# A change to a kernel

A Trainium2 kernel in raw Bass. Each change is traced through the code before it is run; then its result is given, and at the end why.

## The inputs

From the reference program:

~~~python
kernel_name = 'mk_gnn_resnorm_d2_gnn_r8_ab39b9'
~~~

The reference program's inputs, by name, type and shape:

~~~text
x: float32 [1024, 512]
src: int32 [16384]
dst: int32 [16384]
edge_weight: float32 [16384]
L0_gnn_W_gcn: float32 [2, 512, 512]
L0_gnn_b_gcn: float32 [2, 512]
L0_gnn_W_mlp: float32 [2, 512, 512]
L0_gnn_b_mlp: float32 [2, 512]
L1_gnn_W1: float32 [512, 512]
L1_gnn_b1: float32 [512]
L1_gnn_W2: float32 [512, 512]
L1_gnn_b2: float32 [512]
~~~

## The kernel

This version passes the check below. Parts that the changes do not touch are left out, as marked.

~~~python
from contextlib import ExitStack
import concourse.bass as bass
from concourse import mybir
F32 = mybir.dt.float32
F32R = mybir.dt.float32r
BF16 = mybir.dt.bfloat16
I32 = mybir.dt.int32
U8 = mybir.dt.uint8
ALU = mybir.AluOpType
ACT = mybir.ActivationFunctionType
AX = mybir.AxisListType
P = 128
BANK = 512
SLOPE = 0.01
EPS = 1e-5
WINDOW = 12
REGION = 52
PITCH = 64
SLACK = 16
G = 16
R = 2
def gnn_resnorm(nc, x, src, dst, weight, wg, bg, wm, bm, w1, b1, w2, b2, out):
    N, D = x.shape
    E = src.shape[0]
    NB = N // P
    KD = D // P
    CH = E // P
    HALF = NB // 2
    COLS = NB * WINDOW
    NR = -(-(N - WINDOW + 1) // REGION)
    PER = E // N
    assert D == BANK and CH == P and N == 2 * BANK and NB == 8 and KD == 4 and CH * PER == N * PER * CH // N
    STEP = N // CH
    closing = [min(CH - 1, -(-(REGION * (r + 1) + SLACK) // STEP) - 1) for r in range(NR)]
# ... lines 35 to 37 left out
    AHEAD = 5
    LATE_END = NR - 1 - AHEAD
    BOUNDARIES = [(1, 4), (5, 8), (9, 12), (13, 14), (15, 16), (17, 17), (18, 19)]
    assert NR == 20
    BATCHES, b0 = [], 0
# ... lines 43 to 46 left out
    NBATCH = len(BATCHES)
    batch_of = {b: n for n, (b, _) in enumerate(BATCHES)}
    with ExitStack() as ctx:
        start = (nc.sbuf_base + 31) // 32 * 32
        KB = 1024
        ADJ, ATH, B1, B2, WA, WB, SM = (start + k * KB for k in (0, 64, 96, 128, 160, 176, 192))
        SIZES = {F32: 4, F32R: 4, I32: 4, BF16: 2}
        cursor = {}
        def at(name, region, shape, dtype):
            size = SIZES[dtype]
            for n in shape[1:]:
                size *= n
            offset = cursor.get(region, region)
            cursor[region] = offset + (size + 31) // 32 * 32
            return nc.alloc_sbuf_tensor_at(name, shape, dtype, offset=offset)
        def again(region, skip=0):
            cursor[region] = region + skip
        adj = at("adj", ADJ, [P, NB, N], F32)
        cnt = at("cnt", ADJ, [P, NB, N], F32R)
# ... lines 66 to 85 left out
        sel, hot = [], []
        for n, region in enumerate((B1, B1, B2)):
            if n == 2:
                again(B2, 16 * KB)
# ... lines 90 to 109 left out
        again(B2, 16 * KB)
        late_ends = at("late_ends", B2, [P, 2, NB, NR - 1 - LATE_END, WINDOW], F32)
        again(B2)
        bias_rows = at("bias_rows", B2, [3, D], F32)
# ... lines 114 to 138 left out
        bg_raw = at("bg_raw", SM, [P, KD], F32)
        bg_parts = at("bg_parts", SM, [P, KD, 2], F32R)
        flags = at("flags", SM, [1, 8], I32)
        off_row = at("off_row", SM, [1, P], I32)
        none = at("none", SM, [P, P], BF16)
        ones3 = at("ones3", SM, [3, P], F32)
        base_row = at("base_row", SM, [1, P], F32)
        step_row = at("step_row", SM, [1, P], F32)
        cursor[SM] -= 12 * P
        bias_bc = at("bias_bc", SM, [P, D], F32)
        deg_acc = at("deg_acc", SM, [P, NB, REGION], F32)
        LAST = len(BOUNDARIES) - 1
        SUMMED = BOUNDARIES[LAST - 1][1] + 1
        LATE = cursor[SM]
        ramp4 = at("ramp4", SM, [P, 4, P], BF16)
        tables = at("tables", SM, [P, 5, CH, R], BF16)
        src_i = at("src_i", SM, [P, P], I32)
        w_e = at("w_e", SM, [P, P], F32)
        dst_f = at("dst_f", SM, [P, P], F32)
        ramp = at("ramp", SM, [P, P], F32)
        dst_i = at("dst_i", SM, [P, P], I32)
        hi_i = at("hi_i", SM, [P, P], I32)
        lo_i = at("lo_i", SM, [P, P], I32)
        hi_f = at("hi_f", SM, [P, P], F32)
        lo_f = at("lo_f", SM, [P, P], F32)
        rel_f = at("rel_f", SM, [P, P], F32)
        col_f = at("col_f", SM, [P, P], F32)
        w_rest = at("w_rest", SM, [P, P], F32)
        assert cursor[SM] <= nc.sbuf_usable_end, (cursor[SM], nc.sbuf_usable_end)
        cursor[SM] = LATE
        tmp = at("tmp", SM, [P, 3, BANK], F32)
        col_scale = at("col_scale", SM, [P, N], F32)
        assert cursor[SM] <= nc.sbuf_usable_end
        cursor[SM] = LATE
        cnt_sums = at("cnt_sums", SM, [P, N], F32)
        used = [0]
        def columns(n):
            used[0] += n
            assert used[0] <= 200
            return small[:, used[0] - n:used[0]]
        deg, dinv, dis, power = columns(8), columns(8), columns(8), columns(8)
        deg_pos, deg_safe, deg1 = columns(8), columns(8), columns(8)
        deg_most, deg_last = columns(8), columns(8)
        bias_t, b1_t = columns(4), columns(4)
        stats, mean_var, rstd, shift = columns(12), columns(4), columns(4), columns(2)
        pidx, base_low, base_high, base = columns(1), columns(1), columns(1), columns(1)
        over_high, over_low, spill, off, off_sum = columns(1), columns(1), columns(1), columns(1), columns(1)
        ones_col = columns(1)
        bounds, jumps, jumped = columns(NR - 1), columns(NR - 1), columns(NR - 1)
        max_row = small[0:1, 199:200]
        psum = ctx.enter_context(nc.psum_tensor("psum", [P, 8, BANK], F32))
        flat_bytes = psum.rearrange("p b n -> p (b n)").bitcast(U8)
        WIDE = (4, 5, 6, 7)
        ring = []
        fillers = {3: [("wgt0", 0, 0, KD)], 10: [("wgt0", 1, 0, KD), ("wgt0", 2, 0, KD)], 15: [("wgt0", 3, 0, KD)],
                   27: [("wc0", 0, 0, KD)], 31: [("wc0", 1, 0, KD), ("prep", 4, 0, KD)], 34: [("wc0", 2, 0, 2)],
                   40: [("wc0", 2, 2, KD), ("wc0", 3, 0, 2)], 47: [("wc0", 3, 2, KD), ("bias0", 0, 0, KD)],
                   53: [("biasb0", 0, 0, KD), ("wgt1", 0, 0, KD), ("wgt1", 1, 0, KD)],
                   60: [("wgt1", 2, 0, KD), ("wgt1", 3, 0, KD)], 66: [("bias1", 0, 0, KD)],
                   73: [("biasb1", 0, 0, KD), ("wc1", 0, 0, 2)], 79: [("wc1", 0, 2, KD)], 86: [("wc1", 1, 0, 2)],
                   92: [("wc1", 1, 2, KD)], 99: [("wc1", 2, 0, 2)], 105: [("wc1", 2, 2, 3)], 112: [("wc1", 2, 3, KD)],
                   CH - 1: [("wc1", 3, 0, KD)]}
        stops = sorted(set(closing) | set(fillers))
        filling = [(name, i) for c in sorted(fillers) for name, i, k0, k1 in fillers[c] if k1 == KD]
        loads = {15: [16], 31: [32], 47: [48, 64], 73: [80], 86: [96], 105: [112]}
        ring += [("prep", 0, 5), ("prep", 1, 6), ("prep", 2, 7), ("prep", 3, 4)]
        n_fill = [0]
        def in_ring(name, i, banks):
            ring.append((name, i, banks[n_fill[0] % len(banks)]))
            n_fill[0] += 1
        for name, i in filling:
            in_ring(name, i, WIDE)
        for j in range(NB):
            in_ring("at", j, WIDE)
        for name, count in (("at_b", NB), ("dinvb", 2), ("g1_b", KD)):
            for i in range(count):
                in_ring(name, i, WIDE)
        ring += [("g1_a", f, f) for f in range(KD)]
        n_fill[0] = 0
        for name, count in (("deg1", 1), ("h1", 2 * KD), ("y1", NB), ("disb", 2), ("h2", NB), ("g2", 2 * KD),
                            ("h3", 2 * KD), ("y3", NB), ("h4", NB)):
            for i in range(count):
                in_ring(name, i, range(8))
        place = {(name, i): b for name, i, b in ring}
        def bank(name, i=0):
            return psum[:, place[(name, i)], :]
        def sets_made(n):
            return 5 * (n + 1)
        def buffer_of(n):
            return max(0, n - 2) % 3
        def first_of(n):
            return BATCHES[n][0] if n < 3 else 0
        ends_of = [b + n - 1 for b, n in BATCHES]
        def batch_is_used(eng, n):
            if ends_of[n] in closing:
                eng.wait_ge(region_done, closing.index(ends_of[n]) + 1)
            else:
                eng.wait_ge(batch_used, sum(1 for c in ends_of[:n + 1] if c not in closing))
        def copies(r):
            return sum(4 if q % 2 else 2 for q in range(r + 1))
        def ends_at(kind, b0, b1):
            if b0 > LATE_END:
                return late_ends[:, kind, :, b0 - LATE_END - 1:b1 - LATE_END, :]
            return bass.AP(tensor=(cnt if kind else adj), offset=REGION * (b0 + AHEAD) + WINDOW,
                           ap=[[NB * N, P], [N, NB], [REGION, b1 + 1 - b0], [1, WINDOW]])
        sem = lambda name: ctx.enter_context(nc.semaphore(name))
        dst_in, src_in, w_in = sem("dst_in"), sem("src_in"), sem("w_in")
# ... lines 246 to 257 left out
        made, batch_used = sem("made"), sem("batch_used")
        region_done, head_added, evacuated = sem("region_done"), sem("head_added"), sem("evacuated")
        summed, deg_summed, deg_made = sem("summed"), sem("deg_summed"), sem("deg_made")
        adj_ready = sem("adj_ready")
        gen_ready, gen_done, gen_added, gen_step = sem("gen_ready"), sem("gen_done"), sem("gen_added"), sem("gen_step")
        gen_turned = sem("gen_turned")
        deg_ready, pow_ready, dinv_ready = sem("deg_ready"), sem("pow_ready"), sem("dinv_ready")
        wm_high_ready, wm_low_ready = sem("wm_high_ready"), sem("wm_low_ready")
        bg_high, bg_split = sem("bg_high"), sem("bg_split")
# ... lines 267 to 286 left out
        def _(sp):
# ... lines 288 to 292 left out
            sp.dma_start(wm_raw[:], wm[0].rearrange(by_k, p=P)).then_inc(wm_in, 16)
            with nc.allow_non_contiguous_dma(reason="bias columns"):
                sp.dma_start(bg_raw[:], bg[0].rearrange("(k p) -> p k", p=P)).then_inc(bg_in, 16)
                sp.dma_start(b1_t, b1.rearrange("(k p) -> p k", p=P)).then_inc(b1_in, 16)
            sp.dma_start(bias_rows[2:3, :], bm[0:1, :]).then_inc(bm_in, 16)
            sp.wait_ge(done["wgt0"], KD)
# ... lines 299 to 319 left out
        def _(pool):
# ... lines 321 to 324 left out
            pool.iota(base_high, [[0, 1]], base=SLACK, channel_multiplier=STEP, **loose).then_inc(consts, 1)
            pool.iota(bounds, [[REGION, NR - 1]], base=REGION, channel_multiplier=0, **loose).then_inc(consts, 1)
            pool.memset(jumps[:, 0::2], float(2 * BANK - REGION)).then_inc(consts, 1)
            pool.memset(jumps[:, 1::2], float(-2 * BANK - REGION)).then_inc(consts, 1)
            pool.iota(ramp4[:], [[0, 4], [1, P]], base=0, channel_multiplier=0, **loose).then_inc(consts, 1)
            pool.memset(none[:], 0.0).then_inc(consts, 1)
# ... lines 331 to 333 left out
            def split_bg(l):
                pool.wait_ge(bg_in, 16 * (l + 1))
                if l == 1:
                    pool.wait_ge(done["bias0"], 1)
                pool.tensor_copy(bg_parts[:, :, 0], bg_raw[:]).then_inc(bg_high, 1)
                pool.wait_ge(bg_high, l + 1)
                pool.tensor_tensor(bg_parts[:, :, 1], bg_raw[:], bg_parts[:, :, 0].bitcast(F32),
                                   ALU.subtract).then_inc(bg_split, 1)
            def to_power(safe, res, count):
                pool.tensor_tensor(res, safe, power[:, 0:count], ALU.pow).then_inc(pow_ready, 1)
            def sum_regions(n):
                pool.wait_ge(head_added, 2 * n + 1)
                region = lambda r: adj[:, :, REGION * r:REGION * (r + 1)]
                for r in range(BOUNDARIES[n - 1][1] + 1 if n else 1, BOUNDARIES[n][1] + 1):
                    if r > 1:
                        pool.wait_ge(summed, r - 1)
                    pool.tensor_tensor(deg_acc[:], region(0) if r == 1 else deg_acc[:], region(r), ALU.add)\
                        .then_inc(summed, 1)
            split_bg(0)
            sum_regions(0)
            split_bg(1)
            for n in range(1, LAST):
                sum_regions(n)
            pool.wait_ge(deg_ready, 1)
            to_power(deg_safe, dinv, NB)
            def add_loops(counts, read):
                diag = bass.AP(tensor=counts, offset=0, ap=[[NB * N, P], [N + P, NB], [1, P]])
                pool.tensor_tensor(diag, diag.bitcast(F32), ident[:].unsqueeze(1).broadcast_to([P, NB, P]),
                                   ALU.add).then_inc(diag_added, 1)
                pool.wait_ge(diag_added, 1)
                pool.tensor_tensor(cnt_sums[:], read[:, 0, :], read[:, 1, :], ALU.add).then_inc(sums_added, 1)
                for h in range(2, NB):
                    pool.wait_ge(sums_added, h - 1)
                    pool.tensor_tensor(cnt_sums[:], cnt_sums[:], read[:, h, :], ALU.add).then_inc(sums_added, 1)
            pool.wait_ge(adj_ready, 1)
            pool.wait_ge(evacuated, copies(NR - 1))
            pool.wait_ge(x_low_made, NB)
            uncovered = pool.value_load(flags[0:1, 0:1], min_val=0, max_val=1)
            with pool.If(uncovered > 0):
                add_loops(cnt_all, cnt_all[:])
            with pool.Else():
                add_loops(cnt, cnt[:].bitcast(F32))
            pool.wait_ge(taken["deg1"], 1)
            to_power(deg1, dis, NB)
            def to_rstd(b, count):
                pool.wait_ge(var_ready, count)
                r = rstd[:, 2 * (b % 2):2 * (b % 2) + 2]
                pool.tensor_tensor(r[:, 1:2], r[:, 0:1], power[:, 0:1], ALU.pow).then_inc(rstd_ready, 1)
# ... lines 382 to 384 left out
            for b in range(NB):
                pool.wait_ge(x1_low_made, NB)
                pool.tensor_tensor(xs[:, b, :], xs[:, b, :], bias_bc[:], ALU.add).then_inc(rested, 1)
            for b in range(NB):
                to_rstd(b, NB + b + 1)
        @block.scalar
        def _(act):
            def copy(dest, source, **kw):
                return act.activation(dest, source, ACT.Copy, **kw)
            act.wait_ge(prep_done, 1)
            copy(tables[:, 0], bank("prep", 0)[:, 0:P].unsqueeze(2).broadcast_to([P, P, R])).then_inc(low_ready, 1)
            act.wait_ge(prep_done, 2)
            copy(tables[:, 2], bank("prep", 1)[:, 0:P].unsqueeze(2).broadcast_to([P, P, R]))\
                .then_inc(first_term_ready, 1)
            act.wait_ge(prep_done, 4)
            copy(tables[:, 1], bank("prep", 3)[:, 0:P].unsqueeze(2).broadcast_to([P, P, R])).then_inc(column_ready, 1)
            act.wait_ge(rest_ready, 1)
            copy(tables[:, 3], w_rest[:].unsqueeze(2).broadcast_to([P, P, R])).then_inc(second_term_ready, 1)
            def split_wm(l, ks):
                act.wait_ge(wm_next_in if l else wm_in, 16)
                if l == 1:
                    act.wait_ge(done["bias0"], 1)
                for k in ks:
                    copy(wm_high[:, k, :], (wm_next if l else wm_raw)[:, k, :]).then_inc(wm_high_ready, 1)
            def evacuate(r):
                d0 = REGION * r
                slot = psum[:, 2 * (r % 2):2 * (r % 2) + 2, :].rearrange("p k (h d) -> p k h d", d=PITCH)
                act.wait_ge(region_done, r + 1)
                if r % 2 == 0:
                    d1 = min(d0 + PITCH, N)
                else:
                    d1 = min(d0 + REGION, N)
                for n, (b0, b1) in enumerate(BOUNDARIES):
                    if b0 + AHEAD == r:
                        act.wait_ge(head_added, 2 * (n + 1))
                lead = WINDOW if r % 2 else 0
                copy(adj[:, :, d0 + lead:d1], slot[:, 0, :, lead:d1 - d0]).then_inc(evacuated, 1)
                copy(cnt[:, :, d0 + lead:d1], slot[:, 1, :, lead:d1 - d0]).then_inc(evacuated, 1)
                if r % 2:
                    last = min(r + 1, NR - 1)
                    for kind in range(2):
                        ends = bass.AP(tensor=psum, offset=(2 * (r % 2) + kind) * BANK,
                                       ap=[[8 * BANK, P], [PITCH, NB], [REGION, last + 1 - r], [1, WINDOW]])
                        copy(ends_at(kind, r, last), ends).then_inc(evacuated, 1)
            def upper_fill(name, i):
                act.wait_ge(done[name], i + 1)
                if name.startswith("biasb"):
                    if name == "biasb0":
                        copy(bias_t, bank(name)[:, 0:KD]).then_inc(taken[name], 1)
                    else:
                        copy(bias_bc[:], bank(name)).then_inc(taken[name], 1)
                elif name.startswith("bias"):
                    if name == "bias1":
                        act.wait_ge(done["biasb0"], 1)
                    copy(bias_rows[0:2, :], bank(name)[0:2, :]).then_inc(taken[name], 1)
                else:
                    dest = {"wgt0": wgt_high, "wgt1": wgt_high, "wc0": wca_high, "wc1": wcb_high}[name]
                    copy(dest[:, i, :], bank(name, i)).then_inc(high_made[name], 1)
            for c in stops:
                if c in closing:
                    evacuate(closing.index(c))
                for name, i, k0, k1 in fillers.get(c, []):
                    if k1 == KD and name != "prep":
                        upper_fill(name, i)
                if c == 3:
                    split_wm(0, range(3))
                if c == closing[0]:
                    split_wm(0, range(3, KD))
                if c == 47:
                    split_wm(1, range(KD))
            def upper_at(name, h, j):
                act.wait_ge(done[name], j + 1)
                if name == "at" and j == 0:
                    act.wait_ge(done["wc1"], KD)
                copy(at_high[:, h * HALF:(h + 1) * HALF, j * P:(j + 1) * P],
                     bank(name, j).rearrange("p (b n) -> p b n", b=HALF)).then_inc(high_made[name], 1)
            def upper_x(j):
                if j == 0:
                    act.wait_ge(x_in, 16)
                    act.wait_ge(dinv_ready, 1)
                copy(x_high[:, j, :], x_raw[:, j, :], scale=dinv[:, j:j + 1]).then_inc(x_high_made, 1)
            upper_at("at", 0, 0)
            for j in range(NB):
                upper_x(j)
                if j + 1 < NB:
                    upper_at("at", 0, j + 1)
            for j in range(NB):
                upper_at("at_b", 1, j)
            for f in range(KD):
                act.wait_ge(done["g1_a"], f + 1)
                copy(g1_high[:, f, 0:BANK], bank("g1_a", f)).then_inc(high_made["g1_a"], 1)
            for f in range(KD):
                act.wait_ge(done["g1_b"], f + 1)
                copy(g1_high[:, f, BANK:], bank("g1_b", f)).then_inc(high_made["g1_b"], 1)
            def bias_row(n):
                act.wait_ge(taken["h1"], n + 1)
                act.activation(tmp[:, n % 3, :], tmp[:, n % 3, :], ACT.Identity,
                               bias=bias_t[:, n % KD:n % KD + 1]).then_inc(h1_biased, 1)
            def upper_row(n):
                h, f = divmod(n, KD)
                act.wait_ge(leaked, n + 1)
                copy(h1_high[:, f, h * BANK:(h + 1) * BANK], tmp[:, n % 3, :]).then_inc(row_high, 1)
            for n in range(2 * KD):
                bias_row(n)
# ... lines 489 to 491 left out
            for i in range(NB):
                act.wait_ge(done["y1"], i + 1)
                copy(y1_high[:, i, :], bank("y1", i), scale=dinv[:, i:i + 1]).then_inc(high_made["y1"], 1)
            for i in range(NB):
                act.wait_ge(shift_ready, i + 1)
                act.activation(xs[:, i, :], tmp[:, i % 3, :], ACT.Identity, bias=shift[:, i % 2:i % 2 + 1],
                               scale=rstd[:, 2 * (i % 2) + 1:2 * (i % 2) + 2]).then_inc(x1_ready, 1)
                act.wait_ge(x1_ready, i + 1)
                copy(x1_high[:, i, :], xs[:, i, :], scale=dis[:, i:i + 1]).then_inc(x1_high_made, 1)
            act.wait_ge(w1_in, 16)
            for k in range(KD):
                copy(w1_high[:, k, :], w1_raw[:, k, :]).then_inc(w1_high_made, 1)
            act.wait_ge(w2_in, 16)
            for k in range(KD):
                copy(w2_high[:, k, :], w2_raw[:, k, :]).then_inc(w2_high_made, 1)
            for n in range(2 * KD):
                h, f = divmod(n, KD)
                act.wait_ge(done["g2"], n + 1)
                copy(g2_high[:, f, h * BANK:(h + 1) * BANK], bank("g2", n)).then_inc(high_made["g2"], 1)
            act.wait_ge(b1_in, 16)
            for n in range(2 * KD):
# ... lines 513 to 516 left out
                act.wait_ge(h3_biased, n + 1)
                copy(h3_high[:, f, h * BANK:(h + 1) * BANK], row).then_inc(row_high, 1)
            for i in range(NB):
                act.wait_ge(done["y3"], i + 1)
                copy(y3_high[:, i, :], bank("y3", i), scale=dis[:, i:i + 1]).then_inc(high_made["y3"], 1)
        @block.tensor
        def _(pe):
            order = {(name, i): n for n, (name, i, _) in enumerate(ring)}
            def claim(name, i=0):
                b = place[(name, i)]
                for other, k, c in reversed(ring[:order[(name, i)]]):
                    if c == b:
                        if other == "prep":
                            if k in (0, 3):
                                pe.wait_ge(low_ready if k == 0 else column_ready, 1)
                            elif k == 1:
                                pe.wait_ge(weights_ready, 3)
                            else:
# ... lines 535 to 537 left out
                        break
                return psum[:, b, :]
            def turn(dest, blocks):
                for n, b in enumerate(blocks):
                    ins = pe.transpose(dest[:, n * P:(n + 1) * P], b, ident[:])
                return ins
            def split_product(dest, stationary, moving, first=True, end=True, ready=None):
                pairs = []
                for k, ((sh, sl), (mh, ml)) in enumerate(zip(stationary, moving)):
                    pairs += [(k, sh, mh)]
                    pairs += [(k, sl, mh)] if sl is not None else []
                    pairs += [(k, sh, ml)] if ml is not None else []
                seen = -1
                for n, (k, s, m) in enumerate(pairs):
                    if ready is not None and k != seen:
                        ready(k)
                        seen = k
                    ins = pe.matmul(dest, s, m, start=first and n == 0, stop=end and n == len(pairs) - 1,
                                    skip_group_check=True)
                return ins
# ... lines 558 to 568 left out
            def load_offsets(c0):
                own = regs[c0 % (2 * G):c0 % (2 * G) + G]
                pe.load(own, off_row[0:1, c0:c0 + G])
                for j, r in enumerate(own):
                    offsets[c0 + j] = pe.snap(r, min_val=0, max_val=4 * (2 * BANK + REGION - 1),
                                              guaranteed_mod_val=0, out_of_modulus=4)
            def window(c, kind):
                return flat_bytes[:, bass.ds(offsets[c] + 4 * kind * BANK, 4 * BANK)].bitcast(F32)\
                    .rearrange("p (h d) -> p h d", d=PITCH)[:, :, 0:WINDOW]
            def clear(r):
                if r >= 2:
                    pe.wait_ge(evacuated, copies(r - 2))
                zeros = ramp4[:].rearrange("p q c -> p (q c)")
                for kind in range(2):
# ... lines 583 to 590 left out
            def where(c):
                n = max(k for k, (b, _) in enumerate(BATCHES) if b <= c)
                return buffer_of(n), c - BATCHES[n][0] + first_of(n)
            def chunk(c):
                buf, own = where(c)
                stationary = sel[buf][:, own, :]
                sums = [window(c, kind) for kind in range(2)]
                for w in sums:
                    pe.lower_ap(w)
                for k in range(4):
                    moving = hot[buf][:, k, own, :].rearrange("p (h d) -> p h d", d=WINDOW)
                    ins = pe.matmul(sums[1 if k == 0 else 0], stationary, moving,
                                    start=False, stop=False, skip_group_check=True)
                return ins
# ... lines 605 to 649 left out
            for c in range(CH):
# ... lines 651 to 656 left out
                if c in closing:
                    ins.then_inc(region_done, 1)
                elif c in ends_of:
                    ins.then_inc(batch_used, 1)
# ... lines 661 to 681 left out
            def turn_adjacency(name, h, j):
                if name == "at":
                    last = min(NR - 1, (P * (j + 1) - 1) // REGION)
                    pe.wait_ge(head_added, 2 * (1 + min(n for n, (_, b1) in enumerate(BOUNDARIES) if b1 >= last)))
                turn(claim(name, j), [adj[:, hb, j * P:(j + 1) * P] for hb in range(h * HALF, (h + 1) * HALF)])\
                    .then_inc(done[name], 1)
            def at_parts(h, j):
                s, c = slice(h * HALF, (h + 1) * HALF), slice(j * P, (j + 1) * P)
                return at_high[:, s, c], at_low[:, s, c]
            def spread(name, h, scales):
                b = claim(name, h)
                for n in range(HALF):
                    hb = h * HALF + n
                    ins = pe.matmul(b[:, n * P:(n + 1) * P], scales[:, hb:hb + 1].broadcast_to([P, P]), ident[:],
                                    start=True, stop=True)
                ins.then_inc(done[name], 1)
            for j in range(3):
                turn_adjacency("at", 0, j)
            pe.wait_ge(evacuated, copies(NR - 1))
            for j in range(NB):
                pe.wait_ge(low_made["at"], j + 1)
# ... lines 703 to 728 left out
            def feature_rows(name, wh, wl, gh, gl, ready):
                for n in range(2 * KD):
                    h, f = divmod(n, KD)
                    s, c = slice(f * P, (f + 1) * P), slice(h * BANK, (h + 1) * BANK)
                    split_product(claim(name, n), [(wh[:, k, s], wl[:, k, s]) for k in range(KD)],
                                  [(gh[:, k, c], gl[:, k, c]) for k in range(KD)],
                                  ready=ready(h) if f == 0 else None).then_inc(done[name], 1)
            def node_rows(name, hh, hl, wh, wl, rows):
                for i in range(NB):
                    s = slice(i * P, (i + 1) * P)
                    split_product(claim(name, i), [(hh[:, k, s], hl[:, k, s]) for k in range(KD)],
                                  [(wh[:, k, :], wl[:, k, :]) for k in range(KD)],
                                  ready=(lambda k: pe.wait_ge(row_low, rows + KD * (i // HALF) + k + 1))
                                  if i % HALF == 0 else None).then_inc(done[name], 1)
# ... lines 743 to 772 left out
            def sum_rows(exact):
                for i in range(NB):
                    s = slice(i * P, (i + 1) * P)
                    if exact:
                        ops = [(cnt[:, j, s], None) for j in range(NB)], \
                              [(y3_high[:, j, :], y3_low[:, j, :]) for j in range(NB)]
                    else:
                        ops = [(cnt_all[:, j, s], None) for j in range(NB)], \
                              [(y3_high[:, j, :].bitcast(F32), y3_low[:, j, :].bitcast(F32)) for j in range(NB)]
                    split_product(claim("h4", i), *ops,
                                  ready=(lambda j: pe.wait_ge(low_made["y3"], j + 1)) if i == 0 else None)\
                        .then_inc(done["h4"], 1)
# ... lines 785 to 798 left out
        def _(dve):
            steps = {"prep": 0, "norm": 0}
            def then(ins):
                steps["prep"] += 1
                ins.then_inc(prep, 1)
                return steps["prep"]
            def after(count):
                dve.wait_ge(prep, count)
# ... lines 807 to 828 left out
            after(b)
            dve.tensor_tensor(off, off_sum, base, ALU.add).then_inc(edge_ready, 1)
            after(a)
            dve.wait_ge(edge_ready, 2)
            dve.scalar_tensor_tensor(out=col_f[:], in0=hi_f[:], scalar=float(WINDOW), in1=rel_f[:],
                                     op0=ALU.mult, op1=ALU.add).then_inc(edge_ready, 1)
            dve.wait_ge(prep_done, 3)
            dve.tensor_scalar(off_row[:], bank("prep", 2)[0:1, 0:P], 4.0, None, ALU.mult).then_inc(off_ready, 1)
            def make(n, k):
# ... lines 838 to 851 left out
                else:
                    dve.wait_ge(made, sets_made(n - 1) + 2)
                    ins = dve.tensor_tensor(sums(k - 1), sums(0), column(k, COLS), ALU.mult)
                ins.then_inc(made, 1)
            def check_windows():
                a = then(dve.tensor_reduce(over_high, rel_f[:], AX.X, ALU.max))
                b = then(dve.tensor_reduce(over_low, rel_f[:], AX.X, ALU.min))
                after(a)
                a = then(dve.tensor_scalar(over_high, over_high, float(1 - WINDOW), None, ALU.add))
                after(a)
                dve.scalar_tensor_tensor(out=spill, in0=over_low, scalar=-1.0, in1=over_high,
                                         op0=ALU.mult, op1=ALU.max).then_inc(spill_ready, 1)
            def take_flag():
                dve.wait_ge(prep_done, 5)
# ... lines 866 to 870 left out
                after(b)
                a = then(dve.tensor_scalar(step_row[:, 0:P - 1], step_row[:, 0:P - 1], float(-WINDOW), None, ALU.add))
                after(a)
                a = then(dve.tensor_tensor(step_row[:], step_row[:], bank("prep", 4)[0:1, 0:P], ALU.max))
                after(a)
                a = then(dve.tensor_reduce(max_row, step_row[:], AX.X, ALU.max))
                after(a)
                dve.tensor_scalar(flags[0:1, 0:1], max_row, 0.0, None, ALU.is_gt).then_inc(flag_ready, 1)
            dve.wait_ge(consts, 8)
            dve.wait_ge(low_ready, 1)
# ... lines 881 to 887 left out
            dve.wait_ge(second_term_ready, 1)
            dve.tensor_tensor(tables[:, 4], w_rest[:].unsqueeze(2).broadcast_to([P, P, R]), tables[:, 3],
                              ALU.subtract).then_inc(weights_ready, 3)
            make(0, 3)
            dve.wait_ge(weights_ready, 3)
            make(0, 4)
            def add_ends(n):
                b0, b1 = BOUNDARIES[n]
                dve.wait_ge(evacuated, copies(b1))
                for kind, sums in enumerate((adj, cnt)):
                    into = bass.AP(tensor=sums, offset=REGION * b0,
                                   ap=[[NB * N, P], [N, NB], [REGION, b1 + 1 - b0], [1, WINDOW]])
                    ends = ends_at(kind, b0, b1)
                    if kind:
                        dve.tensor_tensor(into, into.bitcast(F32), ends.bitcast(F32), ALU.add).then_inc(head_added, 1)
                    else:
                        dve.tensor_tensor(into, into, ends, ALU.add).then_inc(head_added, 1)
            def lower(name, i, dest, tile, high, scale=1.0):
                dve.wait_ge(high_made[name], i + 1)
                dve.scalar_tensor_tensor(out=dest, in0=tile, scalar=scale, in1=high.bitcast(F32),
                                         op0=ALU.mult, op1=ALU.subtract).then_inc(low_made[name], 1)
            def lower_fill(name, i):
                parts = {"wgt0": (wgt_high, wgt_low), "wgt1": (wgt_high, wgt_low), "wc0": (wca_high, wca_low),
                         "wc1": (wcb_high, wcb_low)}
                if name in parts:
                    high, low = parts[name]
                    lower(name, i, low[:, i, :], bank(name, i), high[:, i, :])
            def lower_wm(l):
                for k in range(KD):
                    dve.wait_ge(wm_high_ready, KD * l + k + 1)
                    dve.tensor_tensor(wm_low[:, k, :], (wm_next if l else wm_raw)[:, k, :],
                                      wm_high[:, k, :].bitcast(F32), ALU.subtract).then_inc(wm_low_ready, 1)
            def make_all(n):
                for k in range(5):
                    make(n, k)
            make_all(1)
            make_all(2)
            make(3, 0)
            lower_fill("wgt0", 0)
            for k in range(1, 5):
                make(3, k)
            lower_fill("wgt0", 1)
            lower_fill("wgt0", 2)
            lower_wm(0)
            lower_fill("wgt0", 3)
            make_all(4)
            check_windows()
            lower_fill("wc0", 0)
            make(5, 0)
            make(5, 1)
            lower_fill("wc0", 1)
            for k in range(2, 5):
                make(5, k)
            take_flag()
            lower_fill("wc0", 2)
            add_ends(0)
            make_all(6)
            lower_fill("wc0", 3)
            make(7, 0)
            lower_wm(1)
            for i in range(2):
                lower_fill("wgt1", i)
            for k in range(1, 5):
                make(7, k)
            for i in range(2, KD):
                lower_fill("wgt1", i)
            add_ends(1)
            make_all(8)
            make(9, 0)
            make(9, 1)
            add_ends(2)
            for k in range(2, 5):
                make(9, k)
            lower_fill("wc1", 0)
            lower_fill("wc1", 1)
            uncovered = dve.value_load(flags[0:1, 0:1], min_val=0, max_val=1)
            add_ends(3)
            add_ends(4)
            lower_fill("wc1", 2)
            add_ends(5)
            dve.wait_ge(summed, SUMMED - 1)
            dve.tensor_reduce(deg_most, deg_acc[:], AX.X, ALU.add).then_inc(deg_summed, 1)
            add_ends(LAST)
            with dve.If(uncovered > 0):
                dve.wait_ge(deg_summed, 1)
                dve.wait_ge(evacuated, copies(NR - 1))
                dve.wait_ge(head_added, 2 * len(BOUNDARIES))
                dve.memset(adj[:], 0.0).then_inc(gen_added, 1)
                dve.memset(cnt_all[:], 0.0).then_inc(gen_added, 1)
                dve.tensor_copy(gen_src[:], src_i[:]).then_inc(gen_ready, 1)
                for q in range(BANK // P):
                    dve.tensor_scalar(gen_ramp[:, q * P:(q + 1) * P], ramp4[:, 0, :], float(q * P), None, ALU.add)\
                        .then_inc(gen_step, 1)
                dve.wait_ge(gen_turned, 1)
                dve.tensor_copy(gen_tab[:].rearrange("p a c -> p (a c)"), psum[:, 0, 0:3 * P]).then_inc(gen_step, 1)
                dve.wait_ge(gen_step, 5)
                dve.wait_ge(gen_added, 2)
                with dve.Fori(0, 2) as hf:
                    with dve.Fori(0, NB) as hb:
                        with dve.Fori(0, CH) as c:
                            n = (hf * NB + hb) * CH + c
                            col = bass.ds(c, 1)
                            dve.tensor_scalar(gen_sel[:], ramp4[:, 0, :], gen_tab[:, 1, col], None, ALU.is_equal)
                            dve.tensor_scalar(gen_hot[:, 0, :], gen_ramp[:], gen_tab[:, 0, col],
                                              gen_tab[:, 2, col], ALU.is_equal, ALU.mult)
                            dve.tensor_scalar(gen_hot[:, 1, :], gen_ramp[:], gen_tab[:, 0, col], None,
                                              ALU.is_equal).then_inc(gen_ready, 1)
                            dve.wait_ge(gen_done, n + 1)
                            for kind, sums in enumerate((adj, cnt_all)):
                                into = sums[:, bass.ds(hb, 1), bass.ds(hf * BANK, BANK)]\
                                    .rearrange("p a n -> p (a n)")
                                dve.tensor_tensor(into, into, psum[:, kind, :], ALU.add).then_inc(gen_added, 1)
                            dve.wait_ge(gen_added, 2 * n + 4)
                        dve.tensor_scalar(gen_tab[:, 1, :], gen_tab[:, 1, :], -float(P), None, ALU.add)\
                            .then_inc(gen_step, 1)
                        dve.wait_ge(gen_step, 6 + hf * (NB + 2) + hb)
                    dve.tensor_scalar(gen_tab[:, 1, :], gen_tab[:, 1, :], float(N), None, ALU.add)\
                        .then_inc(gen_step, 1)
                    dve.tensor_scalar(gen_tab[:, 0, :], gen_tab[:, 0, :], -float(BANK), None, ALU.add)\
                        .then_inc(gen_step, 1)
                    dve.wait_ge(gen_step, 5 + (hf + 1) * (NB + 2))
                dve.tensor_reduce(deg, adj[:], AX.X, ALU.add).then_inc(deg_made, 1)
            with dve.Else():
                dve.wait_ge(head_added, 2 * LAST + 1)
                dve.tensor_reduce(deg_last, adj[:, :, REGION * SUMMED:], AX.X, ALU.add).then_inc(deg_summed, 1)
                dve.wait_ge(deg_summed, 2)
                dve.tensor_tensor(deg, deg_most, deg_last, ALU.add).then_inc(deg_made, 1)
            dve.sem_inc(adj_ready, 1)
            def step(ins):
                steps["norm"] += 1
                ins.then_inc(norm, 1)
                dve.wait_ge(norm, steps["norm"])
            dve.wait_ge(deg_made, 1)
            step(dve.tensor_scalar(deg_pos, deg, 0.0, None, ALU.is_gt))
            dve.tensor_scalar(deg_safe, deg, 1.2e-38, None, ALU.max).then_inc(deg_ready, 1)
            def lower_at(name, h, j):
                s, c = slice(h * HALF, (h + 1) * HALF), slice(j * P, (j + 1) * P)
                lower(name, j, at_low[:, s, c], bank(name, j).rearrange("p (b n) -> p b n", b=HALF), at_high[:, s, c])
            def lower_x(j):
                dve.wait_ge(x_high_made, j + 1)
                dve.scalar_tensor_tensor(out=x_low[:, j, :], in0=x_raw[:, j, :], scalar=dinv[:, j:j + 1],
                                         in1=x_high[:, j, :].bitcast(F32), op0=ALU.mult, op1=ALU.subtract)\
                    .then_inc(x_low_made, 1)
            dve.wait_ge(pow_ready, 1)
            dve.tensor_tensor(dinv, dinv, deg_pos, ALU.mult).then_inc(dinv_ready, 1)
            lower_fill("wc1", 3)
            lower_at("at", 0, 0)
            for j in range(NB):
                lower_x(j)
                if j + 1 < NB:
                    lower_at("at", 0, j + 1)
            for j in range(NB):
                lower_at("at_b", 1, j)
            for f in range(KD):
                lower("g1_a", f, g1_low[:, f, 0:BANK], bank("g1_a", f), g1_high[:, f, 0:BANK])
            for h in range(2):
                dve.wait_ge(done["dinvb"], h + 1)
                if h == 0:
                    dve.wait_ge(region_done, NR)
                dve.tensor_copy(col_scale[:, h * BANK:(h + 1) * BANK], bank("dinvb", h)).then_inc(taken["dinvb"], 1)
            for f in range(KD):
                lower("g1_b", f, g1_low[:, f, BANK:], bank("g1_b", f), g1_high[:, f, BANK:])
            dve.wait_ge(done["deg1"], 1)
            dve.tensor_copy(deg1, bank("deg1")[:, 0:NB]).then_inc(taken["deg1"], 1)
            rows = [0, 0]
            def scale_row(name, n):
                r = rows[0]
                rows[0] += 1
                h = n // KD
                dve.wait_ge(done[name], n + 1)
                if r >= 3:
                    dve.wait_ge(row_low, r - 2)
                dve.tensor_tensor(tmp[:, r % 3, :], bank(name, n), col_scale[:, h * BANK:(h + 1) * BANK],
                                  ALU.mult).then_inc(taken[name], 1)
            def lower_row(dest, high, n):
                r = rows[1]
                rows[1] += 1
                h, f = divmod(n, KD)
                c = slice(h * BANK, (h + 1) * BANK)
                dve.wait_ge(row_high, r + 1)
                dve.tensor_tensor(dest[:, f, c], tmp[:, r % 3, :], high[:, f, c].bitcast(F32),
                                  ALU.subtract).then_inc(row_low, 1)
            dve.wait_ge(taken["dinvb"], 2)
            def leak_row(n):
                row = tmp[:, n % 3, :]
                dve.wait_ge(h1_biased, n + 1)
                dve.scalar_tensor_tensor(out=row, in0=row, scalar=SLOPE, in1=row, op0=ALU.mult,
                                         op1=ALU.max).then_inc(leaked, 1)
            for n in range(2 * KD):
                scale_row("h1", n)
# ... lines 1078 to 1087 left out
            def moments(b, z):
                st, mv = stats[:, 6 * (b % 2):6 * (b % 2) + 6], mean_var[:, 2 * (b % 2):2 * (b % 2) + 2]
                step(dve.bn_stats(st, z))
                step(dve.bn_aggr(mv, st))
                dve.tensor_scalar(rstd[:, 2 * (b % 2):2 * (b % 2) + 1], mv[:, 1:2], EPS, None, ALU.add)\
                    .then_inc(var_ready, 1)
            def normalize(b, z, count):
                dve.wait_ge(rstd_ready, count)
                return dve.tensor_scalar(xs[:, b, :], z, mean_var[:, 2 * (b % 2):2 * (b % 2) + 1],
                                         rstd[:, 2 * (b % 2) + 1:2 * (b % 2) + 2], ALU.subtract, ALU.mult)
            def shift_of(b):
                dve.wait_ge(rstd_ready, b + 1)
                if b >= 2:
                    dve.wait_ge(x1_ready, b - 1)
                dve.scalar_tensor_tensor(out=shift[:, b % 2:b % 2 + 1], in0=mean_var[:, 2 * (b % 2):2 * (b % 2) + 1],
                                         scalar=-1.0, in1=rstd[:, 2 * (b % 2) + 1:2 * (b % 2) + 2],
                                         op0=ALU.mult, op1=ALU.mult).then_inc(shift_ready, 1)
            def z_of(b):
                return tmp[:, b % 3, :]
            def lower_x1(b):
                dve.wait_ge(x1_high_made, b + 1)
                dve.scalar_tensor_tensor(out=x1_low[:, b, :], in0=xs[:, b, :], scalar=dis[:, b:b + 1],
                                         in1=x1_high[:, b, :].bitcast(F32), op0=ALU.mult, op1=ALU.subtract)\
                    .then_inc(x1_low_made, 1)
            dve.wait_ge(x_again_in, 16)
            for b in range(NB):
# ... lines 1114 to 1118 left out
                dve.scalar_tensor_tensor(out=z_of(b), in0=bank("h2", b), scalar=dinv[:, b:b + 1], in1=bias_bc[:],
                                         op0=ALU.mult, op1=ALU.add).then_inc(taken["h2"], 1)
                if b:
                    shift_of(b - 1)
                dve.wait_ge(taken["h2"], b + 1)
                step(dve.scalar_tensor_tensor(out=z_of(b), in0=z_of(b), scalar=SLOPE, in1=z_of(b), op0=ALU.mult,
                                              op1=ALU.max))
                step(dve.tensor_tensor(z_of(b), z_of(b), xs[:, b, :], ALU.add))
                moments(b, z_of(b))
                if b:
# ... lines 1129 to 1131 left out
            def lower_w(high_sem, low_sem, raw, high, low):
                for k in range(KD):
                    dve.wait_ge(high_sem, k + 1)
                    dve.tensor_tensor(low[:, k, :], raw[:, k, :], high[:, k, :].bitcast(F32),
                                      ALU.subtract).then_inc(low_sem, 1)
# ... lines 1137 to 1149 left out
            for b in range(NB):
# ... lines 1151 to 1154 left out
                dve.scalar_tensor_tensor(out=z_of(b), in0=bank("h4", b), scalar=dis[:, b:b + 1], in1=xs[:, b, :],
                                         op0=ALU.mult, op1=ALU.add).then_inc(taken["h4"], 1)
                dve.wait_ge(taken["h4"], b + 1)
                moments(b, z_of(b))
                normalize(b, z_of(b), NB + b + 1).then_inc(out_ready, 1)
INPUTS = ["x", "src", "dst", "edge_weight", "L0_gnn_W_gcn", "L0_gnn_b_gcn", "L0_gnn_W_mlp", "L0_gnn_b_mlp",
          "L1_gnn_W1", "L1_gnn_b1", "L1_gnn_W2", "L1_gnn_b2"]
def kernel(**inputs):
# ... lines 1163 to 1167 left out
    for name in INPUTS:
        a = np.ascontiguousarray(inputs[name])
        arrays[f"in_{name}"] = a
        args.append(nc.dram_tensor(f"in_{name}", a.shape, mybir.dt.from_np(a.dtype), kind="ExternalInput").ap())
    out = nc.dram_tensor("out", inputs["x"].shape, F32, kind="ExternalOutput").ap()
# ... lines 1173 to 1176 left out
~~~

## The check

Each version is built for the chip and then run in the instruction-level simulator with its race detector on. The run must end, and the outputs must be finite and agree with the reference within bounds. A version can fail by a data race, a semaphore race, a deadlock, NaN or inf, wrong values, a read of memory that it has not written, or a refusal by the build. The simulator fills memory that was never written with NaN and refuses most reads of bytes that still belong to an earlier tile.

## Change 1, to the kernel above

~~~diff
--- before.py
+++ after.py
@@ -178,7 +178,7 @@
             return small[:, used[0] - n:used[0]]
         deg, dinv, dis, power = columns(8), columns(8), columns(8), columns(8)
         deg_pos, deg_safe, deg1 = columns(8), columns(8), columns(8)
-        deg_most, deg_last = columns(8), columns(8)
+        deg_parts = columns(8 * 3).rearrange("p (h a) -> p h a", a=3)
         bias_t, b1_t = columns(4), columns(4)
         stats, mean_var, rstd, shift = columns(12), columns(4), columns(4), columns(2)
         pidx, base_low, base_high, base = columns(1), columns(1), columns(1), columns(1)
@@ -426,6 +426,15 @@
                         ends = bass.AP(tensor=psum, offset=(2 * (r % 2) + kind) * BANK,
                                        ap=[[8 * BANK, P], [PITCH, NB], [REGION, last + 1 - r], [1, WINDOW]])
                         copy(ends_at(kind, r, last), ends).then_inc(evacuated, 1)
+            def evacuate_last():
+                d18, d19 = REGION * (NR - 2), REGION * (NR - 1)
+                for kind, sums in enumerate((adj, cnt)):
+                    slots = [psum[:, 2 * (r % 2) + kind, :].rearrange("p (h d) -> p h d", d=PITCH) for r in range(2)]
+                    act.wait_ge(region_done, NR - 1)
+                    copy(sums[:, :, d18:d18 + PITCH], slots[0]).then_inc(evacuated, 1)
+                    act.wait_ge(region_done, NR)
+                    copy(sums[:, :, d19 + WINDOW:], slots[1][:, :, WINDOW:N - d19]).then_inc(evacuated, 1)
+                    copy(ends_at(kind, NR - 1, NR - 1), slots[1][:, :, 0:WINDOW].unsqueeze(2)).then_inc(evacuated, 1)
             def upper_fill(name, i):
                 act.wait_ge(done[name], i + 1)
                 if name.startswith("biasb"):
@@ -441,7 +450,9 @@
                     dest = {"wgt0": wgt_high, "wgt1": wgt_high, "wc0": wca_high, "wc1": wcb_high}[name]
                     copy(dest[:, i, :], bank(name, i)).then_inc(high_made[name], 1)
             for c in stops:
-                if c in closing:
+                if c == closing[NR - 1]:
+                    evacuate_last()
+                elif c in closing and c != closing[NR - 2]:
                     evacuate(closing.index(c))
                 for name, i, k0, k1 in fillers.get(c, []):
                     if k1 == KD and name != "prep":
@@ -964,12 +975,24 @@
             add_ends(3)
             add_ends(4)
             lower_fill("wc1", 2)
-            add_ends(5)
+            add_ends(LAST - 1)
             dve.wait_ge(summed, SUMMED - 1)
-            dve.tensor_reduce(deg_most, deg_acc[:], AX.X, ALU.add).then_inc(deg_summed, 1)
-            add_ends(LAST)
+            dve.tensor_reduce(deg_parts[:, :, 0:1], deg_acc[:], AX.X, ALU.add).then_inc(deg_summed, 1)
+            dve.wait_ge(evacuated, copies(NR - 3) + 2)
+            dve.tensor_reduce(deg_parts[:, :, 1:2], adj[:, :, REGION * SUMMED:], AX.X, ALU.add).then_inc(deg_summed, 1)
+            dve.wait_ge(evacuated, copies(NR - 3) + 3)
+            dve.tensor_reduce(deg_parts[:, :, 2:3], ends_at(0, *BOUNDARIES[LAST]), AX.XY, ALU.add)\
+                .then_inc(deg_summed, 1)
+            dve.wait_ge(deg_summed, 3)
+            dve.tensor_reduce(deg, deg_parts[:], AX.X, ALU.add).then_inc(deg_made, 1)
+            def degrees():
+                dve.wait_ge(deg_made, 1)
+                dve.tensor_scalar(deg_safe, deg, 1.2e-38, None, ALU.max).then_inc(deg_ready, 1)
+                dve.tensor_scalar(deg_pos, deg, 0.0, None, ALU.is_gt).then_inc(deg_made, 1)
             with dve.If(uncovered > 0):
-                dve.wait_ge(deg_summed, 1)
+                add_ends(LAST)
+                dve.wait_ge(deg_made, 1)
+                dve.wait_ge(summed, SUMMED - 1)
                 dve.wait_ge(evacuated, copies(NR - 1))
                 dve.wait_ge(head_added, 2 * len(BOUNDARIES))
                 dve.memset(adj[:], 0.0).then_inc(gen_added, 1)
@@ -1006,20 +1029,17 @@
                     dve.tensor_scalar(gen_tab[:, 0, :], gen_tab[:, 0, :], -float(BANK), None, ALU.add)\
                         .then_inc(gen_step, 1)
                     dve.wait_ge(gen_step, 5 + (hf + 1) * (NB + 2))
-                dve.tensor_reduce(deg, adj[:], AX.X, ALU.add).then_inc(deg_made, 1)
+                dve.tensor_reduce(deg, adj[:], AX.X, ALU.add).then_inc(gen_step, 1)
+                dve.wait_ge(gen_step, 5 + 2 * (NB + 2) + 1)
+                degrees()
             with dve.Else():
-                dve.wait_ge(head_added, 2 * LAST + 1)
-                dve.tensor_reduce(deg_last, adj[:, :, REGION * SUMMED:], AX.X, ALU.add).then_inc(deg_summed, 1)
-                dve.wait_ge(deg_summed, 2)
-                dve.tensor_tensor(deg, deg_most, deg_last, ALU.add).then_inc(deg_made, 1)
+                degrees()
+                add_ends(LAST)
             dve.sem_inc(adj_ready, 1)
             def step(ins):
                 steps["norm"] += 1
                 ins.then_inc(norm, 1)
                 dve.wait_ge(norm, steps["norm"])
-            dve.wait_ge(deg_made, 1)
-            step(dve.tensor_scalar(deg_pos, deg, 0.0, None, ALU.is_gt))
-            dve.tensor_scalar(deg_safe, deg, 1.2e-38, None, ALU.max).then_inc(deg_ready, 1)
             def lower_at(name, h, j):
                 s, c = slice(h * HALF, (h + 1) * HALF), slice(j * P, (j + 1) * P)
                 lower(name, j, at_low[:, s, c], bank(name, j).rearrange("p (b n) -> p b n", b=HALF), at_high[:, s, c])
@@ -1029,6 +1049,7 @@
                                          in1=x_high[:, j, :].bitcast(F32), op0=ALU.mult, op1=ALU.subtract)\
                     .then_inc(x_low_made, 1)
             dve.wait_ge(pow_ready, 1)
+            dve.wait_ge(deg_made, 2)
             dve.tensor_tensor(dinv, dinv, deg_pos, ALU.mult).then_inc(dinv_ready, 1)
             lower_fill("wc1", 3)
             lower_at("at", 0, 0)
~~~

### Trace

1. The hunks, in diff order.
 - `columns`: `deg_most, deg_last` (16 columns) become `deg_parts` (24 columns, viewed [P, 8, 3]).
 - Scalar: a new `evacuate_last()` makes six copies for regions 18 and 19, from PSUM banks 0 to 3 into `adj`, `cnt` and `late_ends`, with `region_done` and `evacuated`.
 - Stops loop: at `closing[19]` it calls `evacuate_last`; at `closing[18]` no evacuation is called.
 - Vector: three partial reductions, a final `deg` reduction, and `degrees()`. Semaphores are `summed`, `evacuated`, `deg_summed`, `deg_made`, `deg_ready`.
 - If branch: gains `add_ends(LAST)`, waits, a `gen_step` increment and `degrees()`. The Else branch runs `degrees()` then `add_ends(LAST)`.
 - The `deg_pos`/`deg_safe` code after the branches is removed, and `deg_made >= 2` is waited for before `dinv`.

2. Column budget. 32 + 24 + 24 (`deg_parts`) + 8 + 22 + 4 + 5 + 1 + 57 = 177. `assert used[0] <= 200` holds, and `max_row` is column 199, so it is not shared.

3. `evacuated` totals. `copies(17)` = 9*2 + 9*4 = 54 and `copies(19)` = 60. Regions 0 to 17 still go through `evacuate`, giving 54. `evacuate_last` adds 3 for each kind, 6 in all, reaching 60. The waits of `clear(18)` and `clear(19)` are `copies(16)` and `copies(17)`, both reached before the new function. The final `copies(NR - 1)` is also reached. No wait on `copies(18)` is printed.

4. Closings. STEP = 8. Region 17: ceil(952/8) - 1 = 118. Region 18: ceil(1004/8) - 1 = 125. Region 19: min(127, ...) = 127. Stops at 125 now do nothing; 127 calls `evacuate_last`, then the wc1 3 fill. The PE does not wait for region 18's copies before chunk 127: `clear(19)` needs only 54. No cycle arises from the delay.

5. Shapes in `evacuate_last`. d18 = 936 and d19 = 988. The first copy writes columns 936..999 (64 wide). The second writes 1000..1023 from slot columns 12..35 (24 wide). The third writes `late_ends[:, kind, :, 4:5, :]`, [P, 8, 1, 12], from a [P, 8, 12] slice unsqueezed at 2. The extents match, and the fourth index lies within `NR - 1 - LATE_END` = 5.

6. PSUM. Region 18 lies in banks 0 and 1, region 19 in banks 2 and 3. Both are read after `region_done` 19 and 20 respectively. The banks 0 to 3 are next used by g1_a, after the PE's `pe.wait_ge(evacuated, copies(NR - 1))`. Region 18 reads beside chunk 127's writes touch other banks. This closes.

7. Which waits went with `evacuate(18)`? It held:
 `if b0 + AHEAD == r: act.wait_ge(head_added, 2 * (n + 1))`.
 With AHEAD = 5 the values b0 + 5 are 6, 10, 14, 18, 20, 22, 23. Region 18 matches group n = 3, (13, 14), so the old path waited for `head_added >= 8`. `evacuate_last` has no `head_added` wait.

8. What did that wait protect? For b0 = 13, `ends_at` returns (since 13 <= LATE_END = 14) offset `REGION * (b0 + AHEAD) + WINDOW` = 948, with two runs of 12 at pitch 52. The staged tails are therefore columns 948..959 and 1000..1011 of every block of `adj` and `cnt`. `evacuate(13)` writes them, and `add_ends(3)` on the Vector engine reads them. `evacuate_last` overwrites 936..999 and 1000..1023, covering both runs in both tensors.

9. Is `add_ends(3)` ordered before `evacuate_last` by another chain? It follows `make(9, k)`, `lower_fill("wc1", 0)` and `lower_fill("wc1", 1)` in the Vector queue, and waits for `copies(14)`. The chunks need the batches, whose last `make(9, 4)` precedes `add_ends(3)`. So `region_done` 19 or 20 proves the selectors were made, not that `add_ends(3)` was done.

10. Could a ring claim supply it? Counting `filling` from zero, wc1 0, 1, 2, 3 are entries 17, 18, 19, 20. Banks: 5, 6, 7, 4. The previous occupants are entries 13, 14, 15, 16: wgt1 2, wgt1 3, bias1, biasb1. The first two are lowered before `add_ends(3)`, the last two are taken by the Scalar engine. None needs `lower_fill("wc1", 2)`, the first lowering after `add_ends(4)`. Claim's body is partly left out, as is filler, but the printed ring gives no such dependence.

11. Could the Scalar queue supply it? `evacuate(15)`, `(16)` and `(17)` match no b0 + 5. `upper_fill` waits only on `done`, and on `biasb0` for `bias1`. The last `head_added` wait is at region 14, with value 6, i.e. group 2. Pool's `sum_regions(3)` waits for `head_added` 7, but neither PE nor Scalar waits on `summed` in printed code. The suspicion stays open: reads of 948..959 and 1000..1011 and the later Scalar writes have no ordering edge. In time, `add_ends(3)` may start near chunk 99 and the write comes after 127, so values may survive, yet time is not a semaphore.

12. Partial degrees. SUMMED = 18, so `deg_acc` covers regions 0 to 17 after `summed` 17. `evacuated >= 56` proves `adj` 936..1023 is written. `evacuated >= 57` proves the late end 19; end 18 came in `evacuate(17)`. The XY reduction of [P, 8, 2, 12] yields 8 sums per partition. The tails plus the heads equal the old degree sum, and the final reduce waits for `deg_summed` 3.

13. Else branch. `degrees()` waits for `deg_made` 1, then increments it to 2, and `dinv` waits for 2. `adj_ready` is incremented without waiting for the final `cnt` add, but Pool also waits for `x_low_made` 8, produced later on the strictly FIFO Vector queue. The Trainium skill's PSUM page describes those queues as strict FIFO. The PE's last turns wait for `head_added` 14.

14. If branch. `gen_step` reaches 25 after the loops and 26 after the reduce, matching `5 + 2 * (NB + 2) + 1`. `degrees()` follows. Closed.

15. Ranking. Counts, shapes and the new degree arithmetic hold. The one fault is the lost `head_added >= 8` edge: Scalar overwrites of `adj` and `cnt` columns 936..1023 against the Vector reads in `add_ends(3)`. A detector that goes by semaphore order should report it, whatever the timing. The forecast is a data race, with a pass possible only if an unseen line orders them.

Verdict before the run: it fails with a data race (chance of passing: 12 in 100).

### Result

The version failed with a data race.

~~~text
RaceCondition: Single-core race (core 0)
WRITE(adj_49) without proper synchronization with prior op READ(adj_49) which is DVE instruction #107, but this WRITE is only synchronized with DVE instructions through #104.
Prior Instruction I-4089 : DVE TensorTensor wait:S[evacuated]>=44 out=[dt.float32@adj_49_set+676:[[8192, 128], [1024, 8], [52, 2], [1, 12]]] in=[dt.float32@adj_49_set+676:[[8192, 128], [1024, 8], [52, 2], [1, 12]], dt.float32@adj_49_set+948:[[8192, 128], [1024, 8], [52, 2], [1, 12]]] op=AluOpType.add  update:S[head_added]++1
Current Instruction I-473 : ACT Activation wait:S[region_done]>=19 out=[dt.float32@adj_49_set+936:[[8192, 128], [1024, 8], [1, 64]]] in=[dt.float32@psum_set:[[4096, 128], [1, 512]], 0, 1, 0] func=ActivationFunctionType.Copy  update:S[evacuated]++1
~~~

## Trying a fix

Step 8 found it: the read at 948 waiting `evacuated` >= 44 is `add_ends(3)`, the write at 936 is the first copy of `evacuate_last`. Scalar must regain `head_added` >= 8 before the kind loop, since later copies overwrite 1000..1011 and `cnt` too.

~~~diff
--- before.py
+++ after.py
@@ -429,4 +429,5 @@
             def evacuate_last():
                 d18, d19 = REGION * (NR - 2), REGION * (NR - 1)
+                act.wait_ge(head_added, 2 * (1 + [b0 for b0, _ in BOUNDARIES].index(NR - 2 - AHEAD)))
                 for kind, sums in enumerate((adj, cnt)):
                     slots = [psum[:, 2 * (r % 2) + kind, :].rearrange("p (h d) -> p h d", d=PITCH) for r in range(2)]
~~~

The index of 13 is 3, so Scalar waits for `head_added` 8, after both adds of `add_ends(3)`, before any of its six copies. No cycle appears: those adds need `evacuated` 44, reached at region 14, and the wc1 0 and 1 copies made at stops 92 and 105. The remaining risk is a second race hidden behind the first, in the partial degree reductions or in left-out lines that reuse B2. Chance of passing: 88 in 100.

The patched version passed the check.

The pass confirms that the wait for `head_added` 8 closes the race and that the partial reductions hold for the tested input; it does not show that the uncovered branch ran, and the patched version was not run on a chip. The patch cures the fault and takes back no other part of the change. The wait could equally stand just before the first copy. The forecast's "made at stops 92 and 105" is false: `fillers` completes wc1 0 at 79 and wc1 1 at 92.

## Why change 1 failed

The message gives the rule for two engines: a write by one engine must be synchronized with the other engine's earlier read of the same bytes. The overview page of the Trainium skill also calls unsynced concurrent access to the same memory a real hazard. Before the change, the `head_added` wait inside `evacuate(18)` protected the staged tails. On a chip a late `add_ends(3)` could add data of regions 18 and 19 as tails; how often that would happen was not measured.

The trace in hindsight. The forecast was right, by the real cause. Steps 7 and 8 decided it, and steps 9 to 11 closed the other chains. The message's "only synchronized with DVE instructions through #104" fits three instructions after `make(9, 4)`: two `wc1` lowerings and the add. That numbering is likely, not shown.

Step 6 is false in "next used by g1_a" for the uncovered branch, where, before g1_a, Vector copies `psum[:, 0, 0:3 * P]` from bank 0.

Step 11 is false in "the write comes after 127": the first copy waits only for `region_done` 19, which chunk 125 gives, as the message shows.

Step 10 leaned on the partly left-out `claim`; the result settles that no unseen wait ordered the pair. The pass of the patched version clears the counts and degree arithmetic of steps 3, 5, 12 and 13 for the tested input. It does not show that the branch of step 14 ran.

To carry over. When a change replaces a per-region call with a special-case function, list every wait inside the old call that fired for those regions, and check which staged data in the overwritten columns each wait protected.
